# A change to a kernel

A Trainium2 kernel in raw Bass. Each change is traced through the code before it is run; then its result is given, and at the end why.

## The inputs

The reference program's inputs, by name, type and shape:

~~~text
x: float32 [32, 100, 128]
ctx_1024: float32 [32, 1444, 128]
mask_Bx1xSxS2_ik1: int32 [32, 1, 100, 1444]
mask_BxSxS2_ik1: int32 [32, 100, 1444]
mask_B_ik0: int32 [32]
g_xattn: float32 [4]
g_ffn: float32 [4]
L0_xattn_Wq: float32 [128, 128]
L0_xattn_bq: float32 [128]
L0_xattn_Wk: float32 [128, 128]
L0_xattn_bk: float32 [128]
L0_xattn_Wv: float32 [128, 128]
L0_xattn_bv: float32 [128]
L0_xattn_Wo: float32 [128, 128]
L0_xattn_bo: float32 [128]
L0_ffn_router_w: float32 [8, 128]
L0_ffn_rg: float32 [8, 128, 512]
L0_ffn_ru: float32 [8, 128, 512]
L0_ffn_rd: float32 [8, 512, 128]
L0_ffn_sg: float32 [128, 1024]
L0_ffn_su: float32 [128, 1024]
L0_ffn_sd: float32 [1024, 128]
L1_xattn_W_v: float32 [8, 8]
L1_xattn_W_o: float32 [128, 128]
L1_ffn_gw: float32 [128, 32]
L1_ffn_gb: float32 [32]
L1_ffn_w1: float32 [32, 128, 64]
L1_ffn_b1: float32 [32, 64]
L1_ffn_w3: float32 [32, 128, 64]
L1_ffn_b3: float32 [32, 64]
L1_ffn_w2: float32 [32, 64, 128]
L1_ffn_b2: float32 [32, 128]
L1_ffn_sw1: float32 [128, 128]
L1_ffn_sb1: float32 [128]
L1_ffn_sw3: float32 [128, 128]
L1_ffn_sb3: float32 [128]
L1_ffn_sw2: float32 [128, 128]
L1_ffn_sb2: float32 [128]
L2_xattn_Wq: float32 [128, 128]
L2_xattn_bq: float32 [128]
L2_xattn_Wk: float32 [128, 128]
L2_xattn_bk: float32 [128]
L2_xattn_Wv: float32 [128, 128]
L2_xattn_bv: float32 [128]
L2_xattn_ln_gamma: float32 [128]
L2_xattn_ln_beta: float32 [128]
L2_ffn_router_w: float32 [8, 128]
L2_ffn_gate_w: float32 [8, 352, 128]
L2_ffn_up_w: float32 [8, 352, 128]
L2_ffn_down_w: float32 [8, 128, 352]
L3_xattn_Wq: float32 [128, 128]
L3_xattn_Wk: float32 [128, 128]
L3_xattn_Wv: float32 [128, 128]
L3_xattn_Wo: float32 [128, 128]
L3_ffn_W_r: float32 [128, 128]
L3_ffn_W_k: float32 [128, 128]
L3_ffn_W_v: float32 [128, 128]
L3_ffn_mu_r: float32 [128]
L3_ffn_mu_k: float32 [128]
~~~

## The kernel

This version passes the check below. Parts that the changes do not touch are left out, as marked.

~~~python
import numpy as np
from contextlib import ExitStack
import concourse.bass as bass
from concourse import mybir
F32 = mybir.dt.float32
F32R = mybir.dt.float32r
BF16 = mybir.dt.bfloat16
I32 = mybir.dt.int32
ALU = mybir.AluOpType
ACT = mybir.ActivationFunctionType
AX = mybir.AxisListType
B = 32
S = 100
D = 128
# ... lines 15 to 24 left out
BLK = 4
TOK = BLK * S
NBLK = B // BLK
# ... lines 28 to 37 left out
class Memory:
# ... lines 39 to 41 left out
    def sb(self, name, shape, dt=F32):
        return self.ctx.enter_context(self.nc.sbuf_tensor(f"{self.prefix}_{name}", shape, dt))
    def ps(self, name, shape, dt=F32):
        return self.ctx.enter_context(self.nc.psum_tensor(f"{self.prefix}_{name}", shape, dt))
    def sem(self, name):
        self.sems.append(self.nc.alloc_semaphore(f"{self.prefix}_{name}"))
        return self.sems[-1]
# ... lines 49 to 53 left out
def batch(i, c):
    return (i, c)
def num(b):
    return b[0] * 2 + b[1] if not isinstance(b[0], int) else 2 * b[0] + b[1]
# ... lines 58 to 65 left out
def rstd_steps(nc, dve, step, st, mean, rstd, tmp, var_ready, root_ready, eps):
    me, mo, m2e, m2o = st[:, :, 1], st[:, :, 4], st[:, :, 2], st[:, :, 5]
    ve, t, y = tmp[:, 0, :], tmp[:, 1, :], tmp[:, 2, :]
    step(nc.vector.tensor_tensor(t, me, mo, ALU.add))
    step(nc.vector.tensor_scalar(mean, t, 0.5, None, ALU.mult))
    step(nc.vector.tensor_tensor(t, me, mo, ALU.subtract))
    step(nc.vector.scalar_tensor_tensor(t, t, 0.25, t, ALU.mult, ALU.mult))
    step(nc.vector.tensor_tensor(ve, m2e, m2o, ALU.add))
    step(nc.vector.scalar_tensor_tensor(ve, ve, 1.0 / D, t, ALU.mult, ALU.add))
    nc.vector.tensor_scalar(ve, ve, eps, None, ALU.add).then_inc(var_ready, 1)
    dve.wait_ge(root_ready, 1)
    step(nc.vector.reciprocal(y, tmp[:, 3, :]))
    step(nc.vector.tensor_tensor(t, y, y, ALU.mult))
    step(nc.vector.tensor_tensor(t, t, ve, ALU.mult))
    step(nc.vector.tensor_scalar(t, t, -0.5, 1.5, ALU.mult, ALU.add))
    step(nc.vector.tensor_tensor(rstd, y, t, ALU.mult))
def layernorm_transposed(nc, name, x, xnT, ident):
    with ExitStack() as ctx:
        m = Memory(nc, ctx, name)
        st = m.sb("stats", [S, B, 6])
        mean = m.sb("mean", [S, B])
        rstd = m.sb("rstd", [S, B])
        tmp = m.sb("tmp", [S, 4, B])
        xn = m.sb("xn", [S, 2, BLK, D])
        pt = [m.ps(f"pt{i}", [D, TOK]) for i in range(2)]
        dve_step = m.sem("dve_step")
        var_ready = m.sem("var_ready")
        root_ready = m.sem("root_ready")
        xn_ready = m.sem("xn_ready")
        turned = m.sem("turned")
        stored = m.sem("stored")
        block = ctx.enter_context(nc.Block())
        @block.vector
        def _(dve):
            steps = [0]
            def step(ins):
                steps[0] += 1
                ins.then_inc(dve_step, 1)
                dve.wait_ge(dve_step, steps[0])
# ... lines 105 to 139 left out
def attention_phase(nc, name, x, xnT, ident, w, dram, scale, gate, mask=None, lens=None):
    with ExitStack() as ctx:
        m = Memory(nc, ctx, name)
        sb, ps, sem = m.sb, m.ps, m.sem
# ... lines 144 to 149 left out
        loads = [(wq[:, :, :], w["wq"]), (wo[:, :], w["wo"]), (blk[:, :], w["blk"])]
# ... lines 151 to 175 left out
        st = sb("stats", [S, B, 6])
        mean, rstd, tmp = sb("mean", [S, B]), sb("rstd", [S, B]), sb("tmp", [S, 4, B])
        xn = sb("xn", [S, 2, BLK, D])
# ... lines 179 to 211 left out
        kv_in, weights_in, pad_ready = sem("kv_in"), sem("weights_in"), sem("pad_ready")
# ... lines 213 to 227 left out
        dve_step = sem("dve_step")
        var_ready, root_ready = sem("var_ready"), sem("root_ready")
        xn_ready, turned, stored = sem("xn_ready"), sem("turned"), sem("stored")
# ... lines 231 to 528 left out
        def _(dve):
            steps = {"at": 0}
            def step(ins):
                steps["at"] += 1
                ins.then_inc(dve_step, 1)
                dve.wait_ge(dve_step, steps["at"])
# ... lines 535 to 889 left out
def packed_attention_phase(nc, name, x, xnT, ident, w, dram, scale, gate, lens=None):
    with ExitStack() as ctx:
        m = Memory(nc, ctx, name)
        sb, ps, sem = m.sb, m.ps, m.sem
# ... lines 894 to 899 left out
        loads = [(wq[:, :, :], w["wq"]), (wo[:, :], w["wo"]), (blk[:, :], w["blk"])]
# ... lines 901 to 926 left out
        st = sb("stats", [S, B, 6])
        mean, rstd, tmp = sb("mean", [S, B]), sb("rstd", [S, B]), sb("tmp", [S, 4, B])
        xn = sb("xn", [S, 2, BLK, D])
# ... lines 930 to 949 left out
        kv_in, weights_in, pad_ready = sem("kv_in"), sem("weights_in"), sem("pad_ready")
# ... lines 951 to 965 left out
        dve_step = sem("dve_step")
        var_ready, root_ready = sem("var_ready"), sem("root_ready")
        xn_ready, turned, stored = sem("xn_ready"), sem("turned"), sem("stored")
# ... lines 969 to 1233 left out
        def _(dve):
            steps = {"at": 0}
            def step(ins):
                steps["at"] += 1
                ins.then_inc(dve_step, 1)
                dve.wait_ge(dve_step, steps["at"])
# ... lines 1240 to 1570 left out
def dispatched_ffn_phase(nc, name, x, ident, w, gate, rows_by_slot, rows_by_token):
# ... lines 1572 to 1581 left out
    with ExitStack() as ctx:
        m = Memory(nc, ctx, name)
        sb, ps, sem = m.sb, m.ps, m.sem
# ... lines 1585 to 1589 left out
        before_ = sb("before", [S, S])
        lower = sb("lower", [S, 8, 8])
        st = sb("stats", [S, B, 6])
        mean = sb("mean", [S, B])
        rstd = sb("rstd", [S, B])
        rms = sb("rms", [S, B])
        tmp = sb("tmp", [S, 4, B])
# ... lines 1597 to 1632 left out
        p_t = ps("t", [D, 512])
        p_r = ps("r", [S, 512])
        p_w = ps("w", [D, 512])
        weights_in = sem("weights_in")
# ... lines 1637 to 1640 left out
        dve_step = sem("dve_step")
        var_ready, root_ready = sem("var_ready"), sem("root_ready")
        xn_ready, copied, turned = sem("xn_ready"), sem("copied"), sem("turned")
# ... lines 1644 to 1661 left out
        def first(g):
# ... lines 1663 to 1790 left out
        def _(act):
# ... lines 1792 to 1795 left out
            def split_x(mth):
# ... lines 1797 to 1804 left out
                act.activation(x_splits(mth)[0], p_t[:, 0:width(mth)], ACT.Copy).then_inc(xh_ready, 1)
            def copy_rows(n):
                act.wait_ge(xn_ready, BLK * (n + 1))
                act.activation(sent[:, BLK * n:BLK * (n + 1), 1, 0:D], sent[:, BLK * n:BLK * (n + 1), 0, 0:D],
                               ACT.Copy).then_inc(copied, 1)
# ... lines 1810 to 1812 left out
            def round_weights(p):
# ... lines 1814 to 1818 left out
                act.activation(wg_hi[:, at:at + PART, :], whole[:, p % 2, 0, :, :], ACT.Copy).then_inc(rounded, 1)
                act.activation(wu_hi[:, at:at + PART, :], whole[:, p % 2, 1, :, :], ACT.Copy).then_inc(rounded, 1)
                act.activation(wd_hi[:, at:at + PART, :], whole[:, p % 2, 2, :, :], ACT.Copy).then_inc(rounded, 1)
            def round_hidden(g):
# ... lines 1823 to 1826 left out
                act.activation(hh[:, g % 2, 0:n], hb[:, g % NH, 0:n], ACT.Copy).then_inc(hh_ready, 1)
            def result(mth):
# ... lines 1829 to 1831 left out
                act.activation(yT[:, 0:width(mth)], p_y[:, 0:width(mth)], ACT.Copy).then_inc(yT_ready, 1)
# ... lines 1833 to 1861 left out
        def _(dve):
            steps = {"at": 0}
            def mark(ins):
                steps["at"] += 1
                ins.then_inc(dve_step, 1)
            def step(ins):
                mark(ins)
                dve.wait_ge(dve_step, steps["at"])
            for b in range(B):
                mark(nc.vector.bn_stats(st[:, b, :], x[:, b, :]))
            dve.wait_ge(dve_step, B)
# ... lines 1873 to 1879 left out
            def normalise(n):
                if n == NBLK - 1:
                    dve.wait_ge(inited, 48)
                for j in range(BLK):
                    b = n * BLK + j
                    nc.vector.tensor_scalar(sent[:, b, 0, 0:D], x[:, b, :], mean[:, b:b + 1], rstd[:, b:b + 1],
                                            ALU.subtract, ALU.mult).then_inc(xn_ready, 1)
# ... lines 1887 to 1894 left out
            def low_x(mth):
# ... lines 1896 to 1898 left out
                nc.vector.tensor_tensor(lo, src, hi.bitcast(F32), ALU.subtract).then_inc(xl_ready, 1)
            def softmax_start(q):
# ... lines 1901 to 1904 left out
                nc.vector.tensor_tensor(prob[:, :, :], prob[:, :, :], bc(col[:, 0, :], 2, E),
                                        ALU.subtract).then_inc(shifted_ready, 1)
            def choose(q):
# ... lines 1908 to 1922 left out
                dve.wait_ge(dve_step, steps["at"])
# ... lines 1924 to 1940 left out
            def split_weights(p):
                at = part_home(p)
                for k, (low, upper) in enumerate(((wg_lo, wg_hi), (wu_lo, wu_hi), (wd_lo, wd_hi))):
                    dve.wait_ge(rounded, 3 * p + k + 1)
                    nc.vector.tensor_tensor(low[:, at:at + PART, :], whole[:, p % 2, k, :, :],
                                            upper[:, at:at + PART, :].bitcast(F32), ALU.subtract).then_inc(w_split, 1)
# ... lines 1947 to 1952 left out
            def hidden_low(g):
                n = width(group(g))
                dve.wait_ge(hh_ready, g + 1)
                nc.vector.tensor_tensor(hl[:, g % 2, 0:n], hb[:, g % NH, 0:n], hh[:, g % 2, 0:n].bitcast(F32),
                                        ALU.subtract).then_inc(hl_ready, 1)
# ... lines 1958 to 2001 left out
        def _(pe):
            def turn(mth):
# ... lines 2004 to 2007 left out
                if mth < NBLK:
                    for j in range(BLK):
                        pe.wait_ge(xn_ready, BLK * mth + j + 1)
# ... lines 2011 to 2055 left out
            def down(g):
                mth, at = group(g), weights_of(g)
                n = width(mth)
                if first(g) and needed(mth):
                    pe.wait_ge(yT_ready, mth)
                pe.wait_ge(hl_ready, g + 1)
                product(p_y[:, 0:n], wd_hi[:, at, :], wd_lo[:, at, :], hh[:, g % 2, 0:n], hl[:, g % 2, 0:n],
                        start=first(g), stop=(final(mth) == g)).then_inc(down_done, 1)
# ... lines 2064 to 2095 left out
def grouped_ffn_phase(nc, name, x, ident, w, gate, scratch):
# ... lines 2097 to 2105 left out
    with ExitStack() as ctx:
        m = Memory(nc, ctx, name)
        sb, ps, sem = m.sb, m.ps, m.sem
# ... lines 2109 to 2117 left out
        st = sb("stats", [S, B, 6])
        mean = sb("mean", [S, B])
        rstd = sb("rstd", [S, B])
        tmp = sb("tmp", [S, 4, B])
        xn = sb("xn", [S, 2, BLK, D])
        xT = sb("xT", [D, 2, TOK])
        xh, xl = sb("xh", [D, NBLK, TOK], F32R), sb("xl", [D, NBLK, TOK], F32R)
# ... lines 2125 to 2135 left out
        wT = sb("wT", [E, 2, TOK])
        wb = sb("wb", [D, 2, ROUTED, TOK])
        early = wb[:, 1, :, :].rearrange("p c t -> p (c t)")
        NH = 4
        gs = sb("gs", [D, 2, TOK])
        hb = sb("hb", [D, NH, TOK])
        hh, hl = sb("hh", [D, 2, TOK], F32R), sb("hl", [D, 2, TOK], F32R)
        yT = sb("yT", [D, TOK])
# ... lines 2144 to 2146 left out
        p_t = ps("t", [D, 512])
        p_r = ps("r", [S, 512])
        p_w = ps("w", [D, 512])
        weights_in, router_in = sem("weights_in"), sem("router_in")
        part_in = [sem(f"part_in{i}") for i in range(len(PARTS))]
        rounded, w_split = sem("rounded"), sem("w_split")
        dve_step = sem("dve_step")
        var_ready, root_ready = sem("var_ready"), sem("root_ready")
        xn_ready, turned = sem("xn_ready"), sem("turned")
# ... lines 2156 to 2233 left out
        def _(act):
            act.wait_ge(var_ready, 1)
            act.activation(tmp[:, 3, :], tmp[:, 0, :], ACT.Sqrt).then_inc(root_ready, 1)
            def split_x(n):
# ... lines 2238 to 2241 left out
                act.activation(xT[:, n % 2, :], p_t[:, 0:TOK], ACT.Copy).then_inc(xT_ready, 1)
                act.activation(xh[:, n, :], p_t[:, 0:TOK], ACT.Copy).then_inc(xh_ready, 1)
# ... lines 2244 to 2246 left out
            def weights_copy(n):
# ... lines 2248 to 2251 left out
                act.activation(wT[:, n % 2, :], p_w[0:E, 0:TOK], ACT.Copy).then_inc(wT_ready, 1)
            def round_weights(p):
                act.wait_ge(part_in[p], 48)
                c0, c1 = PARTS[p]
                act.activation(wg_hi[:, c0:c1, :], whole(p)[:, 0, :, :], ACT.Copy).then_inc(rounded, 1)
                act.activation(wu_hi[:, c0:c1, :], whole(p)[:, 1, :, :], ACT.Copy).then_inc(rounded, 1)
                act.activation(wd_hi[:, c0:c1, :], whole(p)[:, 2, :, :], ACT.Copy).then_inc(rounded, 1)
            def round_hidden(g):
# ... lines 2260 to 2266 left out
                act.activation(hh[:, g % 2, :], hb[:, g % NH, :], ACT.Copy).then_inc(hh_ready, 1)
            def result(n):
# ... lines 2269 to 2271 left out
                act.activation(yT[:, :], p_y[:, 0:TOK], ACT.Identity, bias=bshared[:, 0:1]).then_inc(yT_ready, 1)
            def silu(g):
# ... lines 2274 to 2277 left out
                act.activation(gs[:, g % 2, :], p_g[g % 2][:, 0:TOK], ACT.Silu, bias=bg[:, c:c + 1]).then_inc(silu_ready, 1)
# ... lines 2279 to 2304 left out
        def _(dve):
            steps = {"at": 0}
            def mark(ins):
                steps["at"] += 1
                ins.then_inc(dve_step, 1)
            def settle():
                dve.wait_ge(dve_step, steps["at"])
            def step(ins):
                mark(ins)
                settle()
            for b in range(B):
                mark(nc.vector.bn_stats(st[:, b, :], x[:, b, :]))
# ... lines 2317 to 2319 left out
            rstd_steps(nc, dve, step, st, mean[:, :], rstd[:, :], tmp, var_ready, root_ready, 1e-5)
            def normalise(n):
                if n >= 2:
                    dve.wait_ge(turned, n - 1)
                for j in range(BLK):
                    b = n * BLK + j
                    nc.vector.tensor_scalar(xn[:, n % 2, j, :], x[:, b, :], mean[:, b:b + 1], rstd[:, b:b + 1],
                                            ALU.subtract, ALU.mult).then_inc(xn_ready, 1)
            def low_x(n):
                dve.wait_ge(xh_ready, n + 1)
                nc.vector.tensor_tensor(xl[:, n, :], xT[:, n % 2, :], xh[:, n, :].bitcast(F32), ALU.subtract).then_inc(xl_ready, 1)
            def shift_logits(p):
# ... lines 2332 to 2335 left out
                nc.vector.tensor_tensor(prob[:, :, :], prob[:, :, :], bc(col[:, 0, :], 2, E), ALU.subtract).then_inc(shifted_ready, 1)
# ... lines 2337 to 2370 left out
            def split_weights(p):
                c0, c1 = PARTS[p]
                for k, (low, upper) in enumerate(((wg_lo, wg_hi), (wu_lo, wu_hi), (wd_lo, wd_hi))):
                    dve.wait_ge(rounded, 3 * p + k + 1)
                    nc.vector.tensor_tensor(low[:, c0:c1, :], whole(p)[:, k, :, :],
                                            upper[:, c0:c1, :].bitcast(F32), ALU.subtract).then_inc(w_split, 1)
            def hidden(g):
# ... lines 2378 to 2381 left out
                nc.vector.scalar_tensor_tensor(hb[:, g % NH, :], p_u[g % 2][:, 0:TOK], bu[:, c:c + 1], gs[:, g % 2, :],
                                               ALU.add, ALU.mult).then_inc(h_ready, 1)
            def hidden_low(g):
                dve.wait_ge(hh_ready, g + 1)
                nc.vector.tensor_tensor(hl[:, g % 2, :], hb[:, g % NH, :], hh[:, g % 2, :].bitcast(F32),
                                        ALU.subtract).then_inc(hl_ready, 1)
# ... lines 2388 to 2428 left out
        def _(pe):
            done = {"y": 0, "w": 0}
            def turn(n):
                if needed(n):
                    pe.wait_ge(xh_ready, n)
                for j in range(BLK):
                    pe.wait_ge(xn_ready, BLK * n + j + 1)
                    ins = pe.transpose(p_t[:, j * S:(j + 1) * S], xn[:, n % 2, j, :], ident[0:S, 0:S])
# ... lines 2437 to 2468 left out
            def gate_up(g):
# ... lines 2470 to 2476 left out
                product(p_g[g % 2][:, 0:TOK], wg_hi[:, c, :], wg_lo[:, c, :], xh[:, n, :], xl[:, n, :])
                if needed(g - 1):
                    pe.wait_ge(h_ready, g - 1)
                product(p_u[g % 2][:, 0:TOK], wu_hi[:, c, :], wu_lo[:, c, :], xh[:, n, :], xl[:, n, :]).then_inc(gu_ready, 1)
            def down(g):
# ... lines 2482 to 2484 left out
                if c == 1:
                    pe.wait_ge(wT_ready, n + 1)
                    pe.matmul(p_y[:, 0:TOK], bd[:, :], wT[:, n % 2, :], start=False, stop=False)
                pe.wait_ge(hl_ready, g + 1)
                product(p_y[:, 0:TOK], wd_hi[:, c, :], wd_lo[:, c, :], hh[:, g % 2, :], hl[:, g % 2, :],
# ... lines 2490 to 2515 left out
def sorted_ffn_phase(nc, name, x, ident, w, gate, rows_by_slot, rows_by_token):
    E = 8
    I = 352
# ... lines 2519 to 2526 left out
    with ExitStack() as ctx:
        m = Memory(nc, ctx, name)
        sb, ps, sem = m.sb, m.ps, m.sem
# ... lines 2530 to 2532 left out
        before_ = sb("before", [S, S])
        lower = sb("lower", [D, E, E])
        rev = sb("rev", [S, E])
        st = sb("stats", [S, B, 6])
        mean, rstd, tmp = sb("mean", [S, B]), sb("rstd", [S, B]), sb("tmp", [S, 4, B])
# ... lines 2538 to 2540 left out
        xT = sb("xT", [D, 2, TOK])
# ... lines 2542 to 2575 left out
        p_t = ps("t", [D, 512])
        p_w = ps("w", [D, 512])
        p_q = [p_g[0], p_g[1], p_u[0], p_u[1]]
        weights_in = sem("weights_in")
# ... lines 2580 to 2582 left out
        dve_step = sem("dve_step")
        var_ready, root_ready = sem("var_ready"), sem("root_ready")
        xn_ready, turned, xT_ready, logits_ready = sem("xn_ready"), sem("turned"), sem("xT_ready"), sem("logits_ready")
# ... lines 2586 to 2668 left out
        def _(act):
            act.wait_ge(var_ready, 1)
            act.activation(tmp[:, 3, :], tmp[:, 0, :], ACT.Sqrt).then_inc(root_ready, 1)
            def copy_x(n):
# ... lines 2673 to 2675 left out
                act.activation(xT[:, n % 2, :], p_t[:, 0:TOK], ACT.Copy).then_inc(xT_ready, 1)
            def round_weights(t, a):
# ... lines 2678 to 2680 left out
                act.activation(w_hi[:, t % 3, a, :], raw[:, t % 2, a, :], ACT.Copy).then_inc(rounded, 1)
            def split_x(t):
# ... lines 2683 to 2685 left out
                act.activation(gh[:, t % 2, :], p_t[:, :], ACT.Copy).then_inc(gh_ready, 1)
            def round_hidden(u):
# ... lines 2688 to 2691 left out
                act.activation(hh[0:r, u % 2, :], hb[0:r, u % NH, :], ACT.Copy).then_inc(hh_ready, 1)
            def result(t):
# ... lines 2694 to 2696 left out
                act.activation(yT[:, :].rearrange("p (a n) -> p a n", a=2), p_y[:, :, 0:EXPERT_TILE], ACT.Copy).then_inc(yT_ready, 1)
# ... lines 2698 to 2722 left out
        def _(dve):
            steps = {"at": 0}
            def mark(ins):
                steps["at"] += 1
                ins.then_inc(dve_step, 1)
            def step(ins):
                mark(ins)
                dve.wait_ge(dve_step, steps["at"])
            for b in range(B):
                mark(nc.vector.bn_stats(st[:, b, :], x[:, b, :]))
            mark(nc.vector.memset(carry[:, 0, :], 0.0))
            dve.wait_ge(dve_step, steps["at"])
            rstd_steps(nc, dve, step, st, mean[:, :], rstd[:, :], tmp, var_ready, root_ready, 1e-5)
            dve.wait_ge(weights_in, 64)
            dve.wait_ge(consts_made, 4)
            def normalise(n):
                for j in range(BLK):
                    b = n * BLK + j
                    nc.vector.tensor_scalar(sent[:, b, 0:D], x[:, b, :], mean[:, b:b + 1], rstd[:, b:b + 1],
                                            ALU.subtract, ALU.mult).then_inc(xn_ready, 1)
# ... lines 2743 to 2762 left out
            def slots_of_tokens():
# ... lines 2764 to 2768 left out
                dve.wait_ge(dve_step, steps["at"])
# ... lines 2770 to 2778 left out
            def split_weights(t, a):
                dve.wait_ge(rounded, 2 * t + a + 1)
                nc.vector.tensor_tensor(w_lo[:, t % 3, a, :], raw[:, t % 2, a, :], w_hi[:, t % 3, a, :].bitcast(F32),
                                        ALU.subtract).then_inc(w_split, 1)
            def low_x(t):
                dve.wait_ge(gh_ready, t + 1)
                nc.vector.tensor_tensor(gl[:, t % 2, :], p_t[:, :], gh[:, t % 2, :].bitcast(F32), ALU.subtract).then_inc(gl_ready, 1)
# ... lines 2786 to 2791 left out
            def hidden_low(u):
                r = CH[u % NC_][1]
                dve.wait_ge(hh_ready, u + 1)
                nc.vector.tensor_tensor(hl[0:r, u % 2, :], hb[0:r, u % NH, :], hh[0:r, u % 2, :].bitcast(F32),
                                        ALU.subtract).then_inc(hl_ready, 1)
# ... lines 2797 to 2831 left out
        def _(pe):
            def turn_x(n):
                if n > 0:
                    pe.wait_ge(xT_ready, n)
                for j in range(BLK):
                    pe.wait_ge(xn_ready, BLK * n + j + 1)
                    ins = pe.transpose(p_t[:, j * S:(j + 1) * S], sent[:, BLK * n + j, 0:D], ident[0:S, 0:S])
# ... lines 2839 to 2855 left out
            def turn(t):
# ... lines 2857 to 2859 left out
                for j in range(4):
                    ins = pe.transpose(p_t[:, j * D:(j + 1) * D], got[:, t, j, 0:D], ident[:, :])
# ... lines 2862 to 2929 left out
def wide_attention_phase(nc, name, x, xnT, ident, w, dram, gate):
# ... lines 2931 to 2935 left out
    with ExitStack() as ctx:
        m = Memory(nc, ctx, name)
        sb, ps, sem = m.sb, m.ps, m.sem
# ... lines 2939 to 2941 left out
        loads = [(wq[:, :], w["wq"]), (wkT[:, :], w["wkT"]), (bq[:, :], w["bq"]), (bk[:, :], w["bk"])]
# ... lines 2943 to 2953 left out
        qbk = sb("qbk", [S, 4])
        mx = sb("mx", [S, 2, NCH])
        top = sb("top", [S, 2])
        shift = sb("shift", [S, 2])
# ... lines 2958 to 2963 stand in the diff
        p_s = [ps(f"scores{i}", [S, 512]) for i in range(NCH)]
        p_t = [ps(f"turned{i}", [D, 512]) for i in range(2)]
# ... lines 2966 to 2971 stand in the diff
        mask_in = [sem(f"mask_in{i}") for i in range(RINGS)]
        pen_ready = sem("pen_ready")
        q_done, q_ready, qk_done, qk_ready = sem("q_done"), sem("q_ready"), sem("qk_done"), sem("qk_ready")
        scores_done, masked, shift_ready, exp_done = sem("scores_done"), sem("masked"), sem("shift_ready"), sem("exp_done")
        turned, turned_out, pv_done, oT_ready = sem("turned"), sem("turned_out"), sem("pv_done"), sem("oT_ready")
        wv_done, con_ready, dve_step = sem("wv_done"), sem("con_ready"), sem("dve_step")
# ... lines 2978 to 2993 left out
        def _(sp):
            for dst, src in loads:
# ... lines 2996 to 3023 left out
        def _(pool):
            pool.wait_ge(later_in, 64)
            for j in range(B // BLK):
                v = con[:, BLK * j:BLK * (j + 1), :]
                pool.wait_ge(normed, BLK * (j + 1))
                pool.tensor_tensor(v, v, bc(gamma[:, :], 1, BLK), ALU.mult).then_inc(scaled, 1)
                pool.wait_ge(scaled, j + 1)
# ... lines 3031 to 3037 stand in the diff
                    act.wait_ge(qk_done, b)
                act.activation(qT[:, :], p_q[:, 0:S], ACT.Identity, bias=bq[:, 0:1]).then_inc(q_ready, 1)
            def qk_out(b):
# ... lines 3041 to 3043 left out
                act.activation(qk[:, b % 3, :], p_q[:, S:2 * S], ACT.Copy)
                if b >= 4:
                    act.wait_ge(shift_ready, b - 3)
                act.activation(qbk[:, b % 4:b % 4 + 1], p_q[0:S, 2 * S:2 * S + 1], ACT.Copy).then_inc(qk_ready, 1)
# ... lines 3048 to 3055 left out
            def turned_copy(b, g):
# ... lines 3057 to 3059 left out
                n = GT[g] * S
                act.activation(probsT[:, g, 0:n], p_t[(3 * b + g) % 2][:, 0:n], ACT.Copy).then_inc(turned_out, 1)
            def root(i):
# ... lines 3063 to 3071 stand in the diff
                    q_out(i + 3)
                turned_copy(i, 0)
                if i + 3 < B:
# ... lines 3075 to 3081 left out
        def _(dve):
            steps = {"at": 0}
            def step(ins):
                steps["at"] += 1
                ins.then_inc(dve_step, 1)
                dve.wait_ge(dve_step, steps["at"])
# ... lines 3088 to 3101 left out
            def maximum(b):
# ... lines 3103 to 3107 left out
                step(nc.vector.tensor_tensor(top[:, q], qbk[:, r], top[:, q], ALU.subtract))
# ... lines 3109 to 3114 left out
            def context_out(b):
# ... lines 3116 to 3121 left out
                step(nc.vector.bn_stats(st[:, b, :], con[:, b, :]))
            def deviations(i):
                lo, hi = PARTS[i]
                c = slice(lo, hi)
                ve, t, y, root_ = tmp[:, 0, c], tmp[:, 1, c], tmp[:, 2, c], tmp[:, 3, c]
                step(nc.vector.tensor_tensor(t, st[:, c, 1], st[:, c, 4], ALU.add))
                step(nc.vector.tensor_scalar(mean[:, c], t, 0.5, None, ALU.mult))
                step(nc.vector.tensor_tensor(t, st[:, c, 1], st[:, c, 4], ALU.subtract))
                step(nc.vector.scalar_tensor_tensor(t, t, 0.25, t, ALU.mult, ALU.mult))
                step(nc.vector.tensor_tensor(ve, st[:, c, 2], st[:, c, 5], ALU.add))
                step(nc.vector.scalar_tensor_tensor(ve, ve, 1.0 / D, t, ALU.mult, ALU.add))
                nc.vector.tensor_scalar(ve, ve, 1e-5, None, ALU.add).then_inc(var_ready, 1)
            def scales(i):
                lo, hi = PARTS[i]
                c = slice(lo, hi)
                ve, t, y, root_ = tmp[:, 0, c], tmp[:, 1, c], tmp[:, 2, c], tmp[:, 3, c]
# ... lines 3138 to 3142 left out
                step(nc.vector.tensor_tensor(rstd[:, c], y, t, ALU.mult))
            def normalise(b):
                nc.vector.tensor_scalar(con[:, b, :], con[:, b, :], mean[:, b:b + 1], rstd[:, b:b + 1],
                                        ALU.subtract, ALU.mult).then_inc(normed, 1)
            def update_x(j):
# ... lines 3148 to 3155 stand in the diff
            dve.wait_ge(later_in, 64)
            for i in range(B + 2):
                for k in range(NCH):
                    if i + 1 < B:
# ... lines 3160 to 3180 left out
                normalise(b)
            done = sorted(j for js in update_at.values() for j in js)
            for j in range(B // BLK):
                if j not in done:
# ... lines 3185 to 3191 stand in the diff
                pe.matmul(p_q[:, 0:S], wq[:, :], xnT[:, b * S:(b + 1) * S], start=True, stop=True).then_inc(q_done, 1)
            def qk_proj(b):
                pe.wait_ge(q_ready, b + 1)
                pe.matmul(p_q[:, S:2 * S], wkT[:, :], qT[:, :], start=True, stop=True)
# ... lines 3196 to 3206 left out
            def turn(b, g):
# ... lines 3208 to 3213 left out
                for t in range(GT[g]):
# ... lines 3215 to 3217 left out
                    ins = pe.transpose(p_t[(3 * b + g) % 2][0:r, t * S:(t + 1) * S], src, ident[0:S, 0:S])
# ... lines 3219 to 3233 left out
            def values(b):
                pe.wait_ge(oT_ready, b + 1)
                if b > 0:
                    pe.wait_ge(con_ready, b)
# ... lines 3238 to 3249 stand in the diff
                if i >= 2:
                    values(i - 2)
                scores(i + 1, 1)
                pv(i - 1, 1)
# ... lines 3254 to 3262 left out
def channel_mix_phase(nc, name, x, xnT, ident, w, gate):
    with ExitStack() as ctx:
        m = Memory(nc, ctx, name)
        sb, ps, sem = m.sb, m.ps, m.sem
# ... lines 3267 to 3272 stand in the diff
        gated = sb("gated", [D, 2, TOK])
        pos = sb("pos", [D, 2, TOK])
        y = sb("y", [D, 2, TOK])
# ... lines 3276 to 3294 stand in the diff
                sp.dma_start(dst, src).then_inc(weights_in, 16)
        @block.gpsimd
        def _(pool):
            pool.memset(old[:, :, :, :, 0:1], 0.0).then_inc(zeroed, 1)
            pool.wait_ge(weights_in, 16 * len(loads))
# ... lines 3300 to 3306 stand in the diff
                    act.wait_ge(mix_ready, 2 * (num(n) - 1))
                for i in range(2):
                    act.activation(old[:, par(n), i, :, 1:S], src, ACT.Copy, scale=rest[:, i:i + 1]).then_inc(old_ready, 1)
            def activate(n):
                act.wait_ge(rk_done, 2 * num(n) + 1)
                if needed(num(n) - 1):
                    act.wait_ge(y_ready, num(n) - 1)
                act.activation(gated[:, par(n), :], p_rk[par(n)][0][:, 0:TOK], ACT.Sigmoid).then_inc(gate_ready, 1)
                act.wait_ge(rk_done, 2 * num(n) + 2)
                if needed(num(n) - 1):
                    act.wait_ge(v_done, num(n) - 1)
# ... lines 3318 to 3333 stand in the diff
                    dve.wait_ge(old_ready, 2 * num(n) + i + 1)
                    if needed(2 * (num(n) - 2) + i + 1):
                        dve.wait_ge(rk_done, 2 * (num(n) - 2) + i + 1)
                    nc.vector.scalar_tensor_tensor(mix[:, par(n), i, :, :], src, mu[:, i:i + 1], old[:, par(n), i, :, :],
                                                   ALU.mult, ALU.add).then_inc(mix_ready, 1)
            def product(n):
                dve.wait_ge(gate_ready, num(n) + 1)
                dve.wait_ge(v_done, num(n) + 1)
                if needed(num(n) - 1):
                    dve.wait_ge(turned, num(n) - 1)
                nc.vector.tensor_tensor(y[:, par(n), :], p_v[par(n)][:, 0:TOK], gated[:, par(n), :], ALU.mult).then_inc(y_ready, 1)
            def update_x(n):
# ... lines 3346 to 3365 stand in the diff
            def rk(n):
                for i, wt in enumerate((wr, wk)):
                    pe.wait_ge(mix_ready, 2 * num(n) + i + 1)
                    if needed(num(n) - 1):
                        pe.wait_ge((gate_ready, pos_ready)[i], num(n) - 1)
                    pe.matmul(p_rk[par(n)][i][:, 0:TOK], wt[:, :], mix[:, par(n), i, :, :].rearrange("p b s -> p (b s)"),
# ... lines 3372 to 3377 stand in the diff
            def turn(n):
                pe.wait_ge(y_ready, num(n) + 1)
                if needed(num(n) - 1):
                    pe.wait_ge(x_done, num(n) - 1)
# ... lines 3382 to 3402 stand in the diff
        m = Memory(nc, ctx, "setup")
        g = m.sb("g", [D, 8])
        loaded = m.sem("loaded")
        done = m.sem("done")
# ... lines 3407 to 3417 left out
def store_phase(nc, x, out):
    with ExitStack() as ctx:
        stored = ctx.enter_context(nc.semaphore("x_stored"))
        block = ctx.enter_context(nc.Block())
        @block.sync
        def _(sp):
            sp.dma_start(out, x[:, :, :]).then_inc(stored, 16)
            sp.wait_ge(stored, 16)
def flamingo_kernel(nc, A, out):
    with ExitStack() as ctx:
        x = ctx.enter_context(nc.sbuf_tensor("x_res", [S, B, D], F32))
        ident = ctx.enter_context(nc.sbuf_tensor("ident", [D, D], F32))
# ... lines 3430 to 3432 left out
        with nc.sbuf_tensor("xnT_a0", [D, B * S], F32) as xnT:
            w = {k: A["a0_" + k] for k in ("wq", "wk", "wv", "wo", "bq", "bk", "bv", "bo")} | {"blk": A["blk"]}
            packed_attention_phase(nc, "a0", x, xnT, ident, w, dram, DK ** -0.5, gates[0:S, 0:1])
        scratch = [nc.dram_tensor(f"weights_by_token{i}", [32, TOK], F32, kind="Internal").ap() for i in range(2)]
# ... lines 3437 to 3439 left out
        dispatched_ffn_phase(nc, "f0", x, ident, w, gates[0:S, 4:5], rows_by_slot, rows_by_token)
        with nc.sbuf_tensor("xnT_a1", [D, B * S], F32) as xnT:
            w = {k: A["a1_" + k] for k in ("wq", "wk", "wv", "wo")} | {"blk": A["blk"]}
            attention_phase(nc, "a1", x, xnT, ident, w, dram, D ** -0.5, gates[0:S, 1:2], mask=(A["mask1"], A["mask1T"]))
# ... lines 3444 to 3450 stand in the diff
        w = {k: A[f"f2_{k}"] for k in ("rows", "router")} | {"before": A["before"], "lower": A["lower"], "rev": A["rev8"]}
        sorted_ffn_phase(nc, "f2", x, ident, w, gates[0:S, 6:7], rows_by_tile, rows_by_token)
        with nc.sbuf_tensor("xnT_a3", [D, B * S], F32) as xnT:
# ... lines 3454 to 3460 stand in the diff
def host_layout(np, inp):
    f = {k: np.asarray(v) for k, v in inp.items()}
    L = {}
    L["x"] = f["x"].transpose(1, 0, 2)
# ... lines 3465 to 3492 left out
    def first(w):
# ... lines 3494 to 3498 left out
    L["f0_wg"] = first(np.concatenate([f["L0_ffn_sg"], flat(f["L0_ffn_rg"])], axis=1))
    L["f0_wu"] = first(np.concatenate([f["L0_ffn_su"], flat(f["L0_ffn_ru"])], axis=1))
    L["f0_wd"] = last(np.concatenate([f["L0_ffn_sd"], f["L0_ffn_rd"].reshape(-1, D)]))
    L["f0_router"] = f["L0_ffn_router_w"].T
    L["f1_wg"] = first(np.concatenate([f["L1_ffn_sw1"], flat(f["L1_ffn_w1"])], axis=1))
    L["f1_wu"] = first(np.concatenate([f["L1_ffn_sw3"], flat(f["L1_ffn_w3"])], axis=1))
# ... lines 3505 to 3536 left out
~~~

## The check

Each version is built for the chip and then run in the instruction-level simulator with its race detector on. The run must end, and the outputs must be finite and agree with the reference within bounds. A version can fail by a data race, a semaphore race, a deadlock, NaN or inf, wrong values, a read of memory that it has not written, or a refusal by the build. The simulator fills memory that was never written with NaN and refuses most reads of bytes that still belong to an earlier tile. The race detector takes semaphore waits and drains, with what follows from them, as order. Queue order serves between TensorE's matmuls and transposes, except in the row-tile case below; on another engine it does not order a compute instruction's write after an earlier compute instruction's read, whatever the distance. It also counts as data races, when nothing orders them, two engines on one PSUM bank and 32-partition quadrant, reads included; two matmuls from different row tiles of one tiling mode into one bank and quadrant; and two Pool instructions in which different Q7 cores both read or both write the same 16 partitions, the cores being counted from each operand's start partition. A wait on an engine's compute instruction covers its earlier compute instructions. Most reads of SBUF or PSUM bytes last written under another tensor's name are refused, padding included.

## Change 1, to the kernel above

~~~diff
--- before.py
+++ after.py
@@ -2958,6 +2958,7 @@
         rs = sb("rs", [S, 4])
         rrs = sb("rrs", [S, 2])
         oT = sb("oT", [D, S])
+        xn = sb("xn", [S, 2, BLK, D])
         con = sb("con", [S, B, D])
         st = sb("stats", [S, B, 6])
         mean, rstd, tmp = sb("mean", [S, B]), sb("rstd", [S, B]), sb("tmp", [S, 4, B])
@@ -2966,6 +2967,8 @@
         p_o = ps("weighted", [D, 512])
         p_q = ps("q", [D, 512])
         p_c = ps("context", [S, 512])
+        in_var_ready, in_root_ready = sem("in_var_ready"), sem("in_root_ready")
+        xn_ready, in_turned, stored = sem("xn_ready"), sem("in_turned"), sem("stored")
         weights_in, later_in = sem("weights_in"), sem("later_in")
         ctxT_in = [sem(f"ctxT_in{i}") for i in range(RINGS)]
         ctxn_in = [sem(f"ctxn_in{i}") for i in range(RINGS)]
@@ -3031,7 +3034,11 @@
                 pool.tensor_tensor(v, v, bc(beta[:, :], 1, BLK), ALU.add).then_inc(shifted, 1)
         @block.scalar
         def _(act):
-            act.wait_ge(weights_in, 64)
+            act.wait_ge(in_var_ready, 1)
+            act.activation(tmp[:, 3, :], tmp[:, 0, :], ACT.Sqrt).then_inc(in_root_ready, 1)
+            def x_out(n):
+                act.wait_ge(in_turned, n + 1)
+                act.activation(xnT[:, n * TOK:(n + 1) * TOK], p_t[n % 2][:, 0:TOK], ACT.Copy).then_inc(stored, 1)
             def q_out(b):
                 act.wait_ge(q_done, b + 1)
                 if b > 0:
@@ -3063,9 +3070,14 @@
                 act.wait_ge(var_ready, i + 1)
                 lo, hi = PARTS[i]
                 act.activation(tmp[:, 3, lo:hi], tmp[:, 0, lo:hi], ACT.Sqrt).then_inc(root_ready, 1)
+            x_out(0)
+            x_out(1)
+            act.wait_ge(weights_in, 64)
             for b in range(3):
                 q_out(b)
                 qk_out(b)
+                x_out(2 * b + 2)
+                x_out(2 * b + 3)
             for i in range(B):
                 exponential(i)
                 if i + 3 < B:
@@ -3148,8 +3160,27 @@
                 v, r = con[:, BLK * j:BLK * (j + 1), :], x[:, BLK * j:BLK * (j + 1), :]
                 dve.wait_ge(shifted, j + 1)
                 nc.vector.scalar_tensor_tensor(r, v, gate, r, ALU.mult, ALU.add)
+            for b in range(B):
+                steps["at"] += 1
+                nc.vector.bn_stats(st[:, b, :], x[:, b, :]).then_inc(dve_step, 1)
+            dve.wait_ge(dve_step, steps["at"])
+            rstd_steps(nc, dve, step, st, mean[:, :], rstd[:, :], tmp, in_var_ready, in_root_ready, 1e-5)
+            def normal(n):
+                if n >= 2:
+                    dve.wait_ge(in_turned, n - 1)
+                for b in range(n * BLK, (n + 1) * BLK):
+                    nc.vector.tensor_scalar(xn[:, n % 2, b % BLK, :], x[:, b, :], mean[:, b:b + 1], rstd[:, b:b + 1],
+                                            ALU.subtract, ALU.mult).then_inc(xn_ready, 1)
+            normal(0)
+            normal(1)
+            normal(2)
+            normal(3)
             penalty(0)
+            normal(4)
+            normal(5)
             penalty(1)
+            normal(6)
+            normal(7)
             for k in range(NCH):
                 mask_scores(0, k)
             maximum(0)
@@ -3185,7 +3216,13 @@
                     update_x(j)
         @block.tensor
         def _(pe):
-            pe.wait_ge(weights_in, 64)
+            def x_turn(n):
+                if n >= 2:
+                    pe.wait_ge(stored, n - 1)
+                for j in range(BLK):
+                    pe.wait_ge(xn_ready, n * BLK + j + 1)
+                    ins = pe.transpose(p_t[n % 2][:, j * S:(j + 1) * S], xn[:, n % 2, j, :], ident[0:S, 0:S])
+                ins.then_inc(in_turned, 1)
             def q_proj(b):
                 if b > 0:
                     pe.wait_ge(qk_ready, b)
@@ -3238,12 +3275,19 @@
                 else:
                     pe.wait_ge(later_in, 64)
                 pe.matmul(p_c[:, 0:D], oT[:, :], wv[:, :], start=True, stop=True).then_inc(wv_done, 1)
+            x_turn(0)
+            x_turn(1)
+            pe.wait_ge(weights_in, 64)
+            pe.wait_ge(stored, 1)
             for b in range(3):
                 q_proj(b)
                 qk_proj(b)
+                x_turn(2 * b + 2)
+                x_turn(2 * b + 3)
                 if b == 0:
                     for k in range(NCH):
                         scores(0, k)
+            pe.wait_ge(stored, NBLK)
             for i in range(B + 2):
                 scores(i + 1, 0)
                 pv(i - 1, 0)
@@ -3267,6 +3311,9 @@
         wr, wk, wv = sb("wr", [D, D]), sb("wk", [D, D]), sb("wv", [D, D])
         mu = sb("mu", [D, 2])
         loads = [(wr[:, :], w["wr"]), (wk[:, :], w["wk"]), (wv[:, :], w["wv"]), (mu[:, :], w["mu"])]
+        st = sb("stats", [S, B, 6])
+        mean, rstd, tmp = sb("mean", [S, B]), sb("rstd", [S, B]), sb("tmp", [S, 4, B])
+        xn = sb("xn", [S, 2, BLK, D])
         rest = sb("rest", [D, 2])
         old = sb("old", [D, 2, 2, BLK, S])
         mix = sb("mix", [D, 2, 2, BLK, S])
@@ -3276,19 +3323,17 @@
         p_rk = [[ps(f"{n}{i}", [D, 512]) for n in "rk"] for i in range(2)]
         p_v = [ps(f"v{i}", [D, 512]) for i in range(2)]
         p_y = [ps(f"y{i}", [S, 512]) for i in range(2)]
+        in_var_ready, in_root_ready = sem("in_var_ready"), sem("in_root_ready")
+        xn_ready, in_turned, stored = sem("xn_ready"), sem("in_turned"), sem("stored")
+        dve_step = sem("dve_step")
         weights_in = sem("weights_in")
         rest_ready, old_ready, mix_ready = sem("rest_ready"), sem("old_ready"), sem("mix_ready")
         rk_done, gate_ready, pos_ready, act_ready = sem("rk_done"), sem("gate_ready"), sem("pos_ready"), sem("act_ready")
         v_done, y_ready, turned, x_done, zeroed = sem("v_done"), sem("y_ready"), sem("turned"), sem("x_done"), sem("zeroed")
         block = ctx.enter_context(nc.Block())
         def all_blocks(eng, iteration):
-            iteration(batch(0, 0), True)
-            iteration(batch(0, 1), True)
-            iteration(batch(0, 2), True)
-            with eng.Fori(0, (NBLK - 4) // 2) as i:
-                iteration(batch(i, 3), True)
-                iteration(batch(i, 4), True)
-            iteration(batch(0, NBLK - 1), False)
+            for n in range(NBLK):
+                iteration(batch(0, n), n + 1 < NBLK)
         @block.sync
         def _(sp):
             for dst, src in loads:
@@ -3300,7 +3345,11 @@
             pool.tensor_scalar(rest[:, :], mu[:, :], -1.0, 1.0, ALU.mult, ALU.add).then_inc(rest_ready, 1)
         @block.scalar
         def _(act):
-            act.wait_ge(rest_ready, 1)
+            act.wait_ge(in_var_ready, 1)
+            act.activation(tmp[:, 3, :], tmp[:, 0, :], ACT.Sqrt).then_inc(in_root_ready, 1)
+            def x_out(n):
+                act.wait_ge(in_turned, n + 1)
+                act.activation(xnT[:, n * TOK:(n + 1) * TOK], p_v[n % 2][:, 0:TOK], ACT.Copy).then_inc(stored, 1)
             def previous(n):
                 src = xnT[:, bass.ds(num(n) * TOK, TOK)].rearrange("p (b s) -> p b s", s=S)[:, :, 0:S - 1]
                 if needed(2 * (num(n) - 1)):
@@ -3318,16 +3367,35 @@
                 act.activation(pos[:, par(n), :], p_rk[par(n)][1][:, 0:TOK], ACT.Relu).then_inc(pos_ready, 1)
                 act.wait_ge(pos_ready, num(n) + 1)
                 act.activation(pos[:, par(n), :], pos[:, par(n), :], ACT.Square).then_inc(act_ready, 1)
+            x_out(0)
+            act.wait_ge(rest_ready, 1)
             previous(batch(0, 0))
+            x_out(1)
             def iteration(n, more):
+                if num(n) + 2 < NBLK:
+                    x_out(num(n) + 2)
                 if more:
                     previous(nxt(n, 1))
                 activate(n)
             all_blocks(act, iteration)
         @block.vector
         def _(dve):
-            dve.wait_ge(weights_in, 16 * len(loads))
-            dve.wait_ge(zeroed, 1)
+            steps = {"at": 0}
+            def step(ins):
+                steps["at"] += 1
+                ins.then_inc(dve_step, 1)
+                dve.wait_ge(dve_step, steps["at"])
+            for b in range(B):
+                steps["at"] += 1
+                nc.vector.bn_stats(st[:, b, :], x[:, b, :]).then_inc(dve_step, 1)
+            dve.wait_ge(dve_step, steps["at"])
+            rstd_steps(nc, dve, step, st, mean[:, :], rstd[:, :], tmp, in_var_ready, in_root_ready, 1e-5)
+            def normal(n):
+                if n >= 2:
+                    dve.wait_ge(in_turned, n - 1)
+                for b in range(n * BLK, (n + 1) * BLK):
+                    nc.vector.tensor_scalar(xn[:, n % 2, b % BLK, :], x[:, b, :], mean[:, b:b + 1], rstd[:, b:b + 1],
+                                            ALU.subtract, ALU.mult).then_inc(xn_ready, 1)
             def mixed(n):
                 src = xnT[:, bass.ds(num(n) * TOK, TOK)].rearrange("p (b s) -> p b s", s=S)
                 for i in range(2):
@@ -3346,20 +3414,21 @@
                 dve.wait_ge(turned, num(n) + 1)
                 at = x[:, :, :].rearrange("p b d -> p (b d)")[:, bass.ds(num(n) * BLK * D, BLK * D)]
                 nc.vector.scalar_tensor_tensor(at, p_y[par(n)][:, :], gate, at, ALU.mult, ALU.add).then_inc(x_done, 1)
+            normal(0)
+            normal(1)
+            dve.wait_ge(weights_in, 16 * len(loads))
+            dve.wait_ge(zeroed, 1)
             mixed(batch(0, 0))
             def iteration(n, more, first=False):
+                if num(n) + 2 < NBLK:
+                    normal(num(n) + 2)
                 if more:
                     mixed(nxt(n, 1))
                 product(n)
                 if not first:
                     update_x(nxt(n, -1))
-            iteration(batch(0, 0), True, first=True)
-            iteration(batch(0, 1), True)
-            iteration(batch(0, 2), True)
-            with dve.Fori(0, (NBLK - 4) // 2) as i:
-                iteration(batch(i, 3), True)
-                iteration(batch(i, 4), True)
-            iteration(batch(0, NBLK - 1), False)
+            for n in range(NBLK):
+                iteration(batch(0, n), n + 1 < NBLK, first=(n == 0))
             update_x(batch(0, NBLK - 1))
         @block.tensor
         def _(pe):
@@ -3372,6 +3441,7 @@
                               start=True, stop=True).then_inc(rk_done, 1)
             def value(n):
                 pe.wait_ge(act_ready, num(n) + 1)
+                pe.wait_ge(stored, min(NBLK, num(n) + 3))
                 if needed(num(n) - 1):
                     pe.wait_ge(y_ready, num(n) - 1)
                 pe.matmul(p_v[par(n)][:, 0:TOK], wv[:, :], pos[:, par(n), :], start=True, stop=True).then_inc(v_done, 1)
@@ -3382,21 +3452,29 @@
                 for j in range(BLK):
                     ins = pe.transpose(p_y[par(n)][:, j * D:(j + 1) * D], y[:, par(n), j * S:(j + 1) * S], ident[:, :])
                 ins.then_inc(turned, 1)
+            def x_turn(n):
+                if n >= 2:
+                    pe.wait_ge(stored, n - 1)
+                if n >= 4:
+                    pe.wait_ge(y_ready, n - 3)
+                for j in range(BLK):
+                    pe.wait_ge(xn_ready, n * BLK + j + 1)
+                    ins = pe.transpose(p_v[n % 2][:, j * S:(j + 1) * S], xn[:, n % 2, j, :], ident[0:S, 0:S])
+                ins.then_inc(in_turned, 1)
+            x_turn(0)
+            x_turn(1)
             pe.wait_ge(weights_in, 16 * len(loads))
             rk(batch(0, 0))
             def iteration(n, more, first=False):
+                if num(n) + 2 < NBLK:
+                    x_turn(num(n) + 2)
                 if more:
                     rk(nxt(n, 1))
                 if not first:
                     turn(nxt(n, -1))
                 value(n)
-            iteration(batch(0, 0), True, first=True)
-            iteration(batch(0, 1), True)
-            iteration(batch(0, 2), True)
-            with pe.Fori(0, (NBLK - 4) // 2) as i:
-                iteration(batch(i, 3), True)
-                iteration(batch(i, 4), True)
-            iteration(batch(0, NBLK - 1), False)
+            for n in range(NBLK):
+                iteration(batch(0, n), n + 1 < NBLK, first=(n == 0))
             turn(batch(0, NBLK - 1))
 def setup_phase(nc, A, x, ident, gates):
     with ExitStack() as ctx:
@@ -3444,7 +3522,6 @@
         w = {k: A[f"f1_{k}"] for k in ("wg", "wu", "wd", "router", "bg", "bu", "bd", "bshared", "brouter")}
         grouped_ffn_phase(nc, "f1", x, ident, w, gates[0:S, 5:6], scratch)
         with nc.sbuf_tensor("xnT_a2", [D, B * S], F32) as xnT:
-            layernorm_transposed(nc, "ln_a2", x, xnT, ident)
             w = {k: A["a2_" + k] for k in ("wq", "wkT", "wv", "bq", "bk", "bv", "gamma", "beta")}
             wide_attention_phase(nc, "a2", x, xnT, ident, w, dram | {"mask2": A["mask2"], "ctxn": A["ctxn"]}, gates[0:S, 2:3])
         rows_by_tile = nc.dram_tensor("rows_by_tile", [EXPERT_TILES * EXPERT_TILE, ROW], F32, kind="Internal").ap()
@@ -3454,7 +3531,6 @@
             w = {k: A["a3_" + k] for k in ("wq", "wk", "wv", "wo")} | {k: A[k] for k in ("blk", "keyno", "iota")}
             packed_attention_phase(nc, "a3", x, xnT, ident, w, dram, DK ** -0.5, gates[0:S, 3:4], lens=A["lens"])
         with nc.sbuf_tensor("xnT_f3", [D, B * S], F32) as xnT:
-            layernorm_transposed(nc, "ln_f3", x, xnT, ident)
             w = {k: A["f3_" + k] for k in ("wr", "wk", "wv", "mu")}
             channel_mix_phase(nc, "f3", x, xnT, ident, w, gates[0:S, 7:8])
         store_phase(nc, x, out)
~~~

### Trace

1. The diff, hunk by hunk.
   - Wide attention gains `xn` [S,2,4,128] (4096 bytes per partition) and the semaphores `in_var_ready, in_root_ready, xn_ready, in_turned, stored`.
   - ACT there gets a Sqrt on `tmp`, and `x_out(n)`, which copies `p_t[n % 2]` to `xnT`. The `weights_in` wait moves below `x_out(1)`.
   - DVE there gets bn_stats, `rstd_steps` and `normal(0..7)` around the two `penalty` calls.
   - PE there gets `x_turn(n)` into `p_t[n % 2]`, a wait on `stored` 1, and later one on `stored` NBLK.
   - Channel mix gains `st, mean, rstd, tmp, xn`, five semaphores and `dve_step`. Its three `Fori` loops become Python loops over n = 0..7.
   - ACT there gets Sqrt and `x_out` from `p_v[n % 2]`, DVE gets statistics and `normal`, and PE gets `x_turn` into `p_v[n % 2]` plus a `stored` wait in `value`.
   - Both `layernorm_transposed` calls go, and with them the block that wrote `xnT` before each phase.

2. Statistics in wide attention. The 32 `bn_stats` each raise `dve_step`, and `dve.wait_ge(dve_step, steps["at"])` follows. In `rstd_steps` each dependent pair has a step wait. ACT waits `in_var_ready` 1, reads `tmp[:, 0, :]`, writes `tmp[:, 3, :]`, and raises `in_root_ready`, which DVE awaits before the reciprocal. Do the later `deviations` and `root` overwrite values still being read? The `tmp` reads all precede a step wait. `mean` and `rstd` are read last by `normal(7)`, which raises `xn_ready` to 32. PE waits for 32 in `x_turn(7)` before `scores(1, 0)`, whose results come ahead of any statistics of the context. PE's order carries that read forward to DVE's score waits, as far as the printed lines reach.

3. The `xn` slots and `p_t` banks in wide attention. `normal(2)` rewrites slot 0 after `in_turned` 1, which is `x_turn(0)`; `normal(7)` rewrites slot 1 after `in_turned` 6, which is `x_turn(5)`. `x_turn(2)` rewrites bank 0 after `stored` 1; `x_turn(7)` waits `stored` 6, the count `x_out(5)` gives. The main `turn(b, g)` reuses these banks after `pe.wait_ge(stored, NBLK)`. The banks are safe.

4. Reads of `xnT` in wide attention. The first three `q_proj` read columns 0 to 299, all in block 0, and follow `pe.wait_ge(stored, 1)`. Later projections follow `stored` 8. The reader is PE, and the wait is on the copy itself, so this closes.

5. Can the prologue lock? PE runs `x_turn(0)`, `x_turn(1)`, `q_proj(0)`, `qk_proj(0)`, `x_turn(2)`, `x_turn(3)`, then `scores(0, k)`. ACT runs `x_out(0)`, `x_out(1)`, `q_out(0)`, `qk_out(0)`, `x_out(2)`, `x_out(3)`. DVE reaches `normal(3)` with `in_turned` 2 only. `x_turn(4)` needs `stored` 3 and `xn_ready` 20; `normal(4)` needs `in_turned` 3, given before `scores(0, k)`. `x_turn(6)` needs `normal(6)`, which needs `in_turned` 5, given by `x_turn(4)` in trip 1. No cycle is visible; the bodies of `scores` and `penalty` are left out.

6. Space. The extra 4096 bytes of `xn` in wide attention cannot be set against a total, because allocations are left out. Channel mix grows by 768 + 128 + 128 + 512 + 4096 = 5632 bytes. Its PSUM stays at 4 + 2 + 2 = 8 banks.

7. `p_v` in channel mix. `x_turn(2)` writes `p_v[0]` after `stored` 1. `value(0)` writes `p_v[0]` after `stored` 3, so after `x_out(2)`. `x_turn(4)` waits `stored` 3 and `y_ready` 1, and `product(0)` is the reader of `value(0)`. `x_turn(7)` waits `stored` 6 and `y_ready` 4, while the last reader of bank 1 is `product(3)`. `value(5)` to `value(7)` wait `stored` 8. Bank use is ordered, and each wait is met by an earlier line of the other queue (`x_out(n + 2)` precedes `activate(n)`).

8. Reads of `xnT` in channel mix. There are two readers: ACT in `previous` and DVE in `mixed`. For DVE, `dve.wait_ge(old_ready, 2 * num(n) + i + 1)` waits for an ACT compute instruction issued after `x_out(n)`, and a wait on a compute instruction covers earlier compute instructions of that engine. DVE is ordered.

9. ACT's own read. In order, ACT issues:
   - `x_out(0)`: `act.activation(xnT[:, n * TOK:(n + 1) * TOK], p_v[n % 2][:, 0:TOK], ACT.Copy).then_inc(stored, 1)`, writing columns 0 to 399;
   - `act.wait_ge(rest_ready, 1)`;
   - `previous(0)`: `act.activation(old[:, par(n), i, :, 1:S], src, ACT.Copy, scale=rest[:, i:i + 1])`, where `src` is columns 0 to 399 less each sequence's last token.
   Is the write complete when the read begins? `rest_ready` is raised by Pool's `tensor_scalar` on `mu`, which depends only on the weight loads and its own memset. The `mix_ready` wait in `previous` is guarded by `needed(2 * (num(n) - 1))`, which for n = 0 concerns the value −2. No ACT line waits on `stored`. So no semaphore orders the copy before the read.

10. Does ACT's queue order serve instead? The Trainium skill's page on VectorE says a same-engine read after write without a semaphore was measured stale, a ScalarE accumulator output used as the next op's `scale` among the cases, and that the vendor's compiler treats such a pair as needing one. This kernel acts alike in `activate`: the Relu into `pos` raises `pos_ready`, and ACT waits for it before the Square reads `pos`. The check gives queue order as order only between TensorE instructions.

11. Later trips. ACT runs `x_out(1)`, `x_out(2)`, `previous(1)`. `x_out(2)` waits `in_turned` 3, and `x_turn(2)` waited only `stored` 1, so block 1's write (`stored` 2) is not covered. In trip 1, `x_out(3)` waits `in_turned` 4, and `x_turn(3)` itself waits `stored` 2, while `previous(2)` needs `stored` 3. Before it ACT has run `activate(0)`, whose `rk_done` waits concern `rk(0)` and do not follow `value(0)`. The `mix_ready` 2 wait covers only `mixed(0)`. The gap therefore recurs beyond trip 0.

12. Other channel-mix places. `update_x(0)` writes `x` block 0 after `turned` 1, and `normal(0)`'s read is behind `xn_ready` on PE before that. `normal(2)` waits `in_turned` 1. These close.

13. Weighing. The missing order between `x_out(0)` and `previous(0)` on ACT is present on every schedule and concerns the very columns just written. The wide-attention half looks ordered, with the unseen space total the only other risk. The forecast is a data race on `xnT` in the channel mix phase.

Verdict before the run: it fails with a data race (chance of passing: 9 in 100).

### Result

The version failed with a data race.

~~~text
RaceCondition: Single-core race (core 0)
READ(xnT_f3) without proper synchronization with prior op WRITE(xnT_f3) which is Activation instruction #4377, but this READ is only synchronized with Activation instructions through #4376.
Prior Instruction I-82351 : ACT Activation wait:S[f3_in_turned]>=1 out=[dt.float32@xnT_f3_set:[[3200, 128], [1, 400]]] in=[dt.float32@f3_v0_set:[[512, 128], [1, 400]], 0, 1, 0] func=ActivationFunctionType.Copy  update:S[f3_stored]++1
Current Instruction I-82353 : ACT Activation wait:S[f3_rest_ready]>=1 out=[dt.float32@f3_old_set+1:[[1600, 128], [100, 4], [1, 99]]] in=[dt.float32@xnT_f3_set:[[3200, 128], [100, 4], [1, 99]], 0, dt.float32@f3_rest_set:[[2, 128], [1, 1]], 0] func=ActivationFunctionType.Copy  update:S[f3_old_ready]++1
~~~

## Trying a fix

Step 9 of the trace found it. The prior write, #4377, is `x_out(0)` with `f3_in_turned` 1; the refused read is `previous(0)`, whose `f3_rest_ready` wait leaves ACT covered only through #4376. A wait on `stored` inside `previous` also mends step 11's later trips.

~~~diff
--- before.py
+++ after.py
@@ -3352,4 +3352,5 @@
                 act.activation(xnT[:, n * TOK:(n + 1) * TOK], p_v[n % 2][:, 0:TOK], ACT.Copy).then_inc(stored, 1)
             def previous(n):
+                act.wait_ge(stored, num(n) + 1)
                 src = xnT[:, bass.ds(num(n) * TOK, TOK)].rearrange("p (b s) -> p b s", s=S)[:, :, 0:S - 1]
                 if needed(2 * (num(n) - 1)):
~~~

`previous(n)` now waits for the completion of `x_out(n)`, which ACT always issues earlier, so the wait adds no cycle. For n from 1 to 6 ACT has already issued `x_out(n + 1)`, so `stored` may pass the awaited count; both raises come from ACT in order, as in `x_turn(3)`, so this should be safe. No space is added. The remaining risk is a later fault in channel mix that the first race hid; bank and slot waits recount cleanly. Chance of passing: 88 in 100.

The patched version passed the check.

The run confirms the repair in the check; the patched version was not run on a chip. The patch cures the fault and gives up only ACT's freedom to start `previous(0)` and `previous(1)` before the copies that they read complete. "also mends step 11's later trips" is too wide: besides block 0, only block 1, read by `previous(1)` in trip 0, lacked order. From `previous(2)` on, the `pos_ready` wait in `activate` already covered the copy.

## Why change 1 failed

The rule is the check's: queue order serves only between TensorE instructions, so ACT needs a semaphore wait or a drain that covers its own write before its own read. Before the change the removed `layernorm_transposed` block wrote `xnT` ahead of the phase, so no write of it shared this block with `previous`.

On a chip, the Trainium skill's VectorE page measures stale same-engine reads for a just-written tile's tail on VectorE, and for a ScalarE accumulator output used as the next `scale`. It does not measure a plain ScalarE tensor copy followed by a read, so harm here is not settled.

The trace in hindsight. Steps 9 and 10 decided it. Step 11 is partly false: "The gap therefore recurs beyond trip 0" does not hold, though its finding on block 1, which `previous(1)` reads in trip 0, does. ACT's `x_out(2)` waits `in_turned` 3, and before `x_turn(2)` PE passed `rk(0)`, which waits `mix_ready` 2; `mixed(0)` waited `old_ready` 2, so ACT instructions through `previous(0)` are covered, but `x_out(1)`, issued after it, is not. That leaves block 1 open.

`previous(2)`, however, follows the wait on `pos_ready` 1 in `activate(0)`, which step 11 passed over: ACT's own Relu raises it, issued after `x_out(2)`, and a wait on a compute instruction covers that engine's earlier compute instructions. So block 2's copy is covered, and each later block's by the same wait of a later trip.

Steps 5 and 6 left the bodies of `scores` and `penalty` and the space total open; the patched version's pass settles both for the check.

To carry over. When a separate phase that produced a buffer is folded into the consumer's block, check, for each engine that now both writes and reads that buffer, that something orders its write before its read: a semaphore wait on that write or on a later compute instruction of the engine, a drain, or a chain of waits that follows from one.
